# A change to a kernel

A Trainium2 kernel in raw Bass. Each change is traced through the code before it is run; then its result is given, and at the end why.

## The inputs

From the reference program:

~~~python
kernel_name = 'mk_macaron_d1_jaxref_r4_0318c1'
_drawn_inputs = setup_inputs
def setup_inputs(seed: int=0):
    np.random.seed(seed)
    _w = jnp.asarray
    def _L0_attn_setup():
        import jax, jax.numpy as jnp
        import numpy as np
        NUM_HEADS = 16
        ROPE_BASE = 10000.0
        QK_GAIN_INIT = 12.0
        EPS = 1e-06
        ROPE_MASK = jnp.asarray(np.tile([1.0, 0.0], NUM_HEADS // 2), dtype=jnp.float32)
        def _rope_cos_sin(seqlen, head_dim, dtype):
            half = head_dim // 2
            inv_freq = ROPE_BASE ** (-jnp.arange(0, half, dtype=jnp.float32) / half)
            theta = jnp.arange(seqlen, dtype=jnp.float32)[:, None] * inv_freq[None, :]
            return (jnp.cos(theta).astype(dtype), jnp.sin(theta).astype(dtype))
        def _apply_rope(t, cos, sin):
            d2 = t.shape[-1] // 2
            t1, t2 = (t[..., :d2], t[..., d2:])
            c = cos[None, :, None, :]
            s = sin[None, :, None, :]
            return jnp.concatenate([t1 * c - t2 * s, t1 * s + t2 * c], axis=-1)
        def _unit_norm(t):
            return t * jax.lax.rsqrt(jnp.sum(t * t, axis=-1, keepdims=True) + EPS)
        key = jax.random.key(seed)
        k0, k1, k2 = jax.random.split(key, 3)
        B, S, Dm = (2, 512, 512)
        x = jax.random.normal(k0, (B, S, Dm), dtype=jnp.float32)
        w_qkv = jax.random.normal(k1, (Dm, 3 * Dm), dtype=jnp.float32) * Dm ** (-0.5)
        w_out = jax.random.normal(k2, (Dm, Dm), dtype=jnp.float32) * Dm ** (-0.5)
        q_gain = jnp.full((NUM_HEADS,), QK_GAIN_INIT, dtype=jnp.float32)
        return {'x': x, 'w_qkv': w_qkv, 'w_out': w_out, 'q_gain': q_gain}
    _L0_attn_in = _L0_attn_setup()
    def _L0_ffn_setup():
        import jax, jax.numpy as jnp
        import numpy as np
        DIM_IN = 512
        DIM_HIDDEN = 2048
        key = jax.random.key(seed)
        k_x, k_g, k_u, k_d = jax.random.split(key, 4)
        s_in = 1.0 / np.sqrt(DIM_IN)
        s_hid = 1.0 / np.sqrt(DIM_HIDDEN)
        x = jax.random.normal(k_x, (4, 512, DIM_IN), dtype=jnp.float32)
        w_gate = jax.random.uniform(k_g, (DIM_HIDDEN, DIM_IN), jnp.float32, -s_in, s_in)
        w_up = jax.random.uniform(k_u, (DIM_HIDDEN, DIM_IN), jnp.float32, -s_in, s_in)
        w_down = jax.random.uniform(k_d, (DIM_IN, DIM_HIDDEN), jnp.float32, -s_hid, s_hid)
        return {'x': x, 'w_gate': w_gate, 'w_up': w_up, 'w_down': w_down}
    _L0_ffn_in = _L0_ffn_setup()
    _d = {'L0_attn_x': _L0_attn_in['x'], 'L0_attn_w_qkv': _L0_attn_in['w_qkv'], 'L0_attn_w_out': _L0_attn_in['w_out'], 'L0_attn_q_gain': _L0_attn_in['q_gain'], 'L0_ffn_w_gate': _L0_ffn_in['w_gate'], 'L0_ffn_w_up': _L0_ffn_in['w_up'], 'L0_ffn_w_down': _L0_ffn_in['w_down']}
    _x0 = _d['L0_attn_x']
    _d['L0_attn_x'] = jax.random.normal(jax.random.fold_in(jax.random.key(seed), 1), (8, 512, 512), dtype=_x0.dtype)
    del _x0
    return _d
def setup_inputs(seed=0):
    import zlib
    import numpy as np
    out = dict(_drawn_inputs(seed))
    spreads = {'L0_attn_q_gain': (12.0, 0.2)}
    factors = {}
    for name, (base, spread) in spreads.items():
        noise = np.random.default_rng([zlib.crc32(name.encode()), seed]).standard_normal(out[name].shape)
        drawn = base * np.exp(spread * noise) if base else spread * noise
        out[name] = jnp.asarray(drawn.astype(out[name].dtype))
    for name, factor in factors.items():
        out[name] = (out[name] * factor).astype(out[name].dtype)
    return out
~~~

## The kernel

This version passes the check below. Parts that the changes do not touch are left out, as marked.

~~~python
import concourse.bass as bass
from concourse import mybir
from concourse.alu_op_type import AluOpType as ALU
ACT = mybir.ActivationFunctionType
AX_X = mybir.AxisListType.X
RMAX = bass.bass_isa.ReduceOp.max
F32, F16, BF16, I32 = mybir.dt.float32, mybir.dt.float16, mybir.dt.bfloat16, mybir.dt.int32
P = 128
B, S, D, H = 8, 512, 512, 16
HD = D // H
HID = 2048
KC = D // P
TT = S // P
HC = HID // P
HH = H // 2
TH = S // 2
# ... lines 17 to 19 left out
VW = 2 * HD + 2
# ... lines 21 to 27 left out
def build(nc, x, w_qkv, w_out, q_gain, w_gate, w_up, w_down, rope, out):
    def sb(name, cols, dt):
        return nc.alloc_sbuf_tensor(name, [P, cols], dt)
    WG = sb("WG", 2 * KC * HID, F16)[:, :].rearrange("p (s k n) -> p s k n", s=2, k=KC)
    WU = sb("WU", 2 * KC * HID, F16)[:, :].rearrange("p (s k n) -> p s k n", s=2, k=KC)
    WD = sb("WD", 2 * HC * D, F16)[:, :].rearrange("p (s k n) -> p s k n", s=2, k=HC)
# ... lines 34 to 41 stand in the diff
    arena = sb("arena", at, F32)
    def words(name, first=0, n=None):
        a, size = place[name]
        n = size - first if n is None else n
        assert first + n <= size
        return arena[:, a + first:a + first + n]
    def halves(name, first=0, n=None):
        return words(name, first, n).bitcast(F16)
# ... lines 50 to 56 stand in the diff
    def YT(b, hf):
        return YT1[b % 2] if hf else YT0
    QT = halves("qt").rearrange("p (h n) -> p h n", h=HH)
    KT = halves("kt").rearrange("p (h n) -> p h n", h=HH)
    V = halves("v").rearrange("p (t h c) -> p t h c", t=TT, h=HH)
    P32 = words("work", 0, SW)
    PHI = halves("work", SW, SW // 2)
    PLO = halves("work", SW + SW // 2, SW // 2)
    Yf = words("work", 2 * SW, TT * P).rearrange("p (t h c) -> p t h c", t=TT, h=GH)
    qs = [words("work", D * i, D) for i in range(2)]
    qn = [words("work", 2 * D + D * i, D) for i in range(2)]
    ropeU = words("work", 4 * D, D // 2)
    ropeV = words("work", 4 * D + D // 2, D // 2)
    STK = halves("work", 5 * D, HH * ST).rearrange("p (h c) -> p h c", h=2 * HH)
    fH = [words("ffn", TH * i, TH) for i in range(2)]
# ... lines 72 to 78 stand in the diff
    RAWO = WQflat[:, 0:KC * D]
    ident = sb("ident", P, F32)
    ident16 = sb("ident16", P, F16)
    identb = sb("identb", P, BF16)
# ... lines 83 to 96 stand in the diff
    gpow = sb("gpow", 3, F32)
    grec = sb("grec", 3, F32)
    gscale = sb("gscale", 3, F32)
    unscale = sb("unscale", 4, F32)
    stat = sb("stat", 6 * TT, F32)
    mv = sb("mv", 2 * TT, F32)
    var2 = sb("var2", TT, F32)
    rstd = sb("rstd", TT, F32)
    mhalf = sb("mhalf", 2 * HH, F32)
    ss = sb("ss", 4 * HH, F32)
    ss2 = sb("ss2", 4 * HH, F32)
    rn = sb("rn", 4 * HH, F32)
    mneg = sb("mneg", TT * HH, F32)
    mst = sb("mst", TT * MR, F16)
    yrec = sb("yrec", GH * TT, F32)
    lnbias = sb("lnbias", 1, F32)
    psum = nc.alloc_psum_tensor("psum", [P, 8 * 512], F32)
    def ps(b, a=0, n=512):
        return psum[:, b * 512 + a:b * 512 + a + n]
    def ps16(b):
        return psum[:, b * 512:(b + 1) * 512].bitcast(F16)
    QSEG = {3: 0, 2: 512, 0: 896, 1: 1024}
    KSEG = {0: 0, 1: 512, 3: 896, 2: 1024}
    QBANKS, KBANKS = ((3,), (2, 0), (1,)), ((0,), (1, 3), (2,))
# ... lines 121 to 127 stand in the diff
        gu_ps tanh_done a_done gated h_hi h_lo down_done dve_chain pool_chain"""
    s = {n: nc.alloc_semaphore(n) for n in names.split()}
    STEPS = 2 * HC
    FFNS = [(0, 0), (1, 0), (0, 1)] + sum(([(b, 0), (b - 1, 1)] for b in range(2, B)), []) + [(B - 1, 1)]
    steps = [(b, f, i) for b, f in FFNS for i in range(STEPS)]
    place_of_step = {step: j for j, step in enumerate(steps)}
    def ffn_units(j):
        n = len(steps)
        down = [("down", j - 2)] if j >= 2 else []
        gate, up = ([[("gate", j)], [("up", j)]] if j < n else ([], []))
        i = steps[j - 2][2] if down else -1
        units = [gate, up, down] if i % HC == 0 else [down, gate, up]
# ... lines 140 to 142 left out
        if down and i % HC == HC - 1:
# ... lines 144 to 147 left out
    def order():
        o = []
        pieces = [piece for j in range(len(steps) + 2) for piece in ffn_units(j)]
        first_piece = {}
        for n, piece in enumerate(pieces):
# ... lines 153 to 192 stand in the diff
                    normalize(at[0] + LOAD, b + 2, 0, (2 * th, 2 * th + 1))
            if True:
                beside()
        def fill(n, light=True):
            if goal["count"] is not None:
                goal["count"] += n
                return
            now = max(at[0], goal["now"])
            goal["now"] = now + (goal["end"] - now) * n / goal["beats"]
# ... lines 202 to 218 stand in the diff
                if t < TT:
# ... lines 220 to 226 stand in the diff
                    fill(ENDS)
# ... lines 228 to 234 stand in the diff
        def maxima(b, hf, h, w):
            put(("scores max", b, hf, h))
            for bank in range(3):
                fill(w, False)
                put(("row max", b, hf, h, bank))
        def heads(b, hf, w):
            for h in range(GH):
# ... lines 242 to 248 stand in the diff
                put(("scores", b, hf, h), ("exp", b, hf, h, 0))
# ... lines 250 to 256 stand in the diff
                    put(("y out", b, hf, h - 1))
                fill(w)
                put(("exp high", b, hf, h, 1))
                if h:
                    put(("y norm", b, hf, h - 1))
                put(("exp low", b, hf, h, 0))
# ... lines 263 to 290 stand in the diff
                put(("out", b, t), ("out residual", b, t))
            fill(1)
            if goal["count"] is None:
                normalize(at[0], b, 2, (0, 1))
            put(("out part", b, TT - 1), ("out", b, TT - 1), ("out residual", b, TT - 1))
        def attention(b):
            for hf in range(2):
# ... lines 298 to 310 stand in the diff
            if at[0] == first_piece[0, 0, STEPS - 8]:
                normalize(at[0], 1, 0, range(TT))
        for b in range(B):
            if b:
                normalize(at[0], b - 1, 2, (2, 3))
            end = first_piece[b + 1, 0, STEPS - LEFT] if b + 1 < B else first_piece[b - 1, 1, STEPS - LEFT]
            goal["count"] = 0
            attention(b)
            goal.update(now=at[0], end=end, beats=goal["count"], count=None)
            attention(b)
        while at[0] < len(pieces):
            if at[0] == first_piece[B - 1, 1, 2]:
                normalize(at[0], B - 1, 2, (2, 3))
# ... lines 324 to 330 stand in the diff
    def xn_of(b, u, t):
        return t % 2 if (b, u) in ((0, 0), (B - 1, 2)) else 0
    def tile_no(b, hf, t):
        return (2 * b + hf) * TT + t
    def head_no(b, hf, h):
        return b * H + hf * HH + h
    def group_no(b, hf, g):
        return head_no(b, hf, g * GH) // GH
    def half_done(b, f, th):
        return ("out_ready" if f else "x1_done"), TT * b + 2 * th + 2
    def run(stages):
        for stage in ORDER:
            if stage[0] in stages:
                stages[stage[0]](*stage[1:])
    with nc.Block() as block:
        @block.sync
        def _(sp):
# ... lines 348 to 354 stand in the diff
                    sp.wait_ge(s["w_tr"], j - 3)
                sp.dma_start(RAW[j % 4], w.rearrange("(i p) d -> p i d", p=P)).then_inc(s[f"raw{j % 4}"], 16)
                if j >= 4:
                    t = j - 4
                    sp.dma_start(RAWD[t], w_down[t * P:(t + 1) * P, :]).then_inc(s["down_in"], 16)
            sp.dma_start(RAWQ, w_qkv.rearrange("(k p) n -> p k n", p=P)).then_inc(s["qkv_in"], 16)
# ... lines 361 to 377 stand in the diff
        def _(pool):
            n = [0]
            def link(ins):
                n[0] += 1
                ins.then_inc(s["pool_pro"], 1)
                pool.wait_ge(s["pool_pro"], n[0])
            for m in (ident, ident16, identb, maskq):
# ... lines 385 to 387 left out
            link(nc.gpsimd.memset(halves("v"), 1.0))
            for m in (ident, ident16, identb):
# ... lines 390 to 395 left out
            def wait(name, k):
                pool.wait_ge(s[name], k)
            turns = [0]
            def stats(b, u, t):
                wait("var_ready", place_of_norm[b, u, t] + 1)
                nc.gpsimd.tensor_tensor(rstd[:, t:t + 1], var2[:, t:t + 1], mhalf[:, 0:1], ALU.pow).then_inc(s["rstd_ready"], 1)
            def qkv_out(b, hf, t):
                c = slice(16 * (t % 2), 16 * (t % 2) + 16)
                wait("ssq_ready", tile_no(b, hf, t) + 1)
                nc.gpsimd.tensor_tensor(rn[:, c], ss2[:, c], mhalf[:, :], ALU.pow).then_inc(s["r_ready"], 1)
            def rotate(b, hf, t):
# ... lines 407 to 416 left out
                nc.gpsimd.tensor_tensor(W[:, :, hw:HD], ev[:, :, 0:hw], table(HD + hw, hw), ALU.mult).then_inc(s["pool_chain"], 1)
# ... lines 418 to 433 left out
            def pickers(*_):
                wait("wd_lo", 4)
# ... lines 436 to 441 left out
                nc.gpsimd.affine_select(out=krv, in_=krv, compare_op=ALU.is_ge, fill=0.0, base=1,
                                        pattern=[[0, 2], [2, GH], [0, S]], channel_multiplier=-1).then_inc(s["sel_done"], 1)
# ... lines 444 to 446 left out
        def _(act):
            def scale_rows(j):
                act.wait_ge(s["wsent"], j + 1)
                for i in range(4):
                    c, r = 4 * j + i, RAW[j % 4][:, i, :]
                    ins = nc.scalar.activation(r, r, ACT.Copy, scale=wscale[:, c:c + 1])
                ins.then_inc(s["wscaled"], 1)
            scale_rows(0)
            for j in range(8):
# ... lines 456 to 459 left out
                for k in range(KC):
                    nc.scalar.activation(W[:, 0, k, (j % 4) * 512:(j % 4 + 1) * 512], ps((j % 2) * 4 + k), ACT.Copy).then_inc(s["w_hi"], 1)
            act.wait_ge(s["scales"], 1)
            for q in range(4):
                nc.scalar.activation(WD[:, 0, 4 * q:4 * q + 4, :], WD32[:, 2048 * q:2048 * (q + 1)].rearrange("p (k n) -> p k n", n=D),
                                     ACT.Copy, scale=gscale[:, 0:1]).then_inc(s["wd_hi"], 1)
# ... lines 466 to 477 stand in the diff
                if t >= 2:
                    wait("st_lo", i - 1)
                nc.scalar.activation(qn[b2], ps(0), ACT.Square, scale=unscale[:, 1:2]).then_inc(s["sq_done"], 1)
                nc.scalar.activation(qs[b2], ps(0), ACT.Copy, scale=unscale[:, 1:2]).then_inc(s["qs_done"], 1)
            def v_out(b, hf, t):
                wait("v_ps", tile_no(b, hf, t) + 1)
                nc.scalar.activation(V[:, t, :, HD:2 * HD], ps(1, 0, 256).rearrange("p (h c) -> p h c", c=HD),
                                     ACT.Copy, scale=2.0 ** -17).then_inc(s["vhi_done"], 1)
            def stack(b, hf, t):
# ... lines 487 to 491 left out
                nc.scalar.activation(STK[:, :, 0:HD], q3, ACT.Copy)
                nc.scalar.activation(STK[:, 0:HH, HD:2 * HD], q3[:, 0:HH, :], ACT.Copy)
                nc.scalar.activation(STK[:, HH:2 * HH, 2 * HD:ST], q3[:, HH:2 * HH, :], ACT.Copy).then_inc(s["st_hi"], 1)
            def stack_out(b, hf, t):
                wait("qt_ps", tile_no(b, hf, t) + 1)
                nc.scalar.activation(QT[0:ST, :, t * P:(t + 1) * P], ps16(2)[0:ST, :].rearrange("p (h n) -> p h n", h=HH),
                                     ACT.Copy).then_inc(s["qt_ev"], 1)
            def max_rows(b, hf, g):
                wait("mt_ps", group_no(b, hf, g) + 1)
                nc.scalar.activation(QT[ST:ST + MR, g * GH, :], ps16(3)[ST:ST + MR, 0:S], ACT.Copy).then_inc(s["mt_copied"], 1)
            def exp(b, hf, h, m):
# ... lines 503 to 506 left out
                nc.scalar.activation(P32[:, c], ps(0, 0, SW)[:, c], ACT.Exp, bias=lnbias[:, 0:1], scale=hscale[:, c1:c1 + 1]).then_inc(s["exp_done"], 1)
            def exp_high(b, hf, h, m):
# ... lines 509 to 512 left out
                nc.scalar.activation(PHI[:, c], P32[:, c], ACT.Copy).then_inc(s["phi_done"], 1)
            def y_turn(b, hf, g):
                wait("yt_ps", group_no(b, hf, g) + 1)
                nc.scalar.activation(YT(b, hf)[:, 0, g, :], ps(3), ACT.Copy).then_inc(s["yt_hi"], 1)
            def gated(j):
                c = steps[j][2] % HC
                wait("gu_ps", j + 1)
                if j >= 2:
                    wait("h_lo", j - 1)
                nc.scalar.activation(fH[j % 2], ps(4 + j % 2, 0, TH), ACT.Tanh, scale=tscale[:, c:c + 1]).then_inc(s["tanh_done"], 1)
            def parts(j):
# ... lines 524 to 526 left out
                nc.scalar.activation(HP[j % 2][0], fH[j % 2], ACT.Copy).then_inc(s["h_hi"], 1)
            def weights(out_, k):
                if out_:
                    wait("scales", 2)
                    nc.scalar.activation(WO[:, 0], RAWO.rearrange("p (k n) -> p k n", k=KC), ACT.Copy, scale=gscale[:, 2:3]).then_inc(s["pro_hi"], 1)
                else:
                    wait("pro_lo", 1)
                    nc.scalar.activation(WQ[:, 0, k], RAWQ[:, k], ACT.Copy, scale=gscale[:, 1:2]).then_inc(s["pro_hi"], 1)
            run({"split": split, "qk out": qk_out, "v out": v_out, "stack": stack, "stack out": stack_out, "max rows": max_rows,
                 "weights": weights, "exp": exp, "exp high": exp_high, "y turn": y_turn, "gated": gated, "parts": parts})
        @block.vector
        def _(dve):
# ... lines 539 to 541 left out
                n[0] += 1
                ins.then_inc(s["dve_pro"], 1)
                dve.wait_ge(s["dve_pro"], n[0])
            def power_of_two(out, in_):
                link(V_.tensor_scalar(out, in_, LEAST, None, ALU.max))
# ... lines 547 to 553 stand in the diff
            link(V_.tensor_tensor(g4, g0, g3, ALU.mult))
            link(V_.tensor_scalar(hscale[:, :], g2, 2.0 ** -24, None, ALU.mult))
            def w_scales(j):
                c = slice(4 * j, 4 * j + 4)
                dve.wait_ge(s[f"raw{j % 4}"], 16 * (j // 4 + 1))
                link(V_.tensor_reduce(wmax[:, c], RAW[j % 4], AX_X, ALU.max, apply_absolute_value=True))
                power_of_two(wpow[:, c], wmax[:, c])
                link(V_.reciprocal(wrec[:, c], wpow[:, c]))
                V_.tensor_scalar(wscale[:, c], wrec[:, c], 2.0 ** 13, None, ALU.mult).then_inc(s["wsent"], 1)
            w_scales(0)
            w_scales(1)
            for j in range(8):
# ... lines 566 to 568 left out
                for k in range(KC):
                    dve.wait_ge(s["w_hi"], 4 * j + k + 1)
                    c = slice((j % 4) * 512, (j % 4 + 1) * 512)
                    V_.tensor_tensor(W[:, 1, k, c], ps((j % 2) * 4 + k), W[:, 0, k, c], ALU.subtract).then_inc(s["w_lo"], 1)
# ... lines 573 to 575 left out
            for m in range(16):
                q, t = m // 4, m % 4
                dve.wait_ge(s["dn_tr"], m + 1)
                ins = V_.tensor_tensor(WD32v[:, 4 * q:4 * q + 4, t * P:(t + 1) * P], ps(m % 8).rearrange("p (k n) -> p k n", n=P),
# ... lines 580 to 587 left out
            V_.tensor_scalar(gscale[:, 0:1], grec[:, 0:1], 2.0 ** 13, None, ALU.mult).then_inc(s["scales"], 1)
            dve.wait_ge(s["scales"], 1)
            for q in range(4):
                dve.wait_ge(s["wd_hi"], q + 1)
                V_.scalar_tensor_tensor(out=WD[:, 1, 4 * q:4 * q + 4, :].rearrange("p k n -> p (k n)"), in0=WD32[:, 2048 * q:2048 * (q + 1)], scalar=gscale[:, 0:1],
                                        in1=WD[:, 0, 4 * q:4 * q + 4, :].rearrange("p k n -> p (k n)"), op0=ALU.mult, op1=ALU.subtract).then_inc(s["wd_lo"], 1)
            pro_link = link
            links = [0]
            def wait(name, k):
                dve.wait_ge(s[name], k)
            def chained(ins):
                links[0] += 1
                ins.then_inc(s["dve_chain"], 1)
                wait("dve_chain", links[0])
            def stats(b, u, t):
                if u:
                    wait(f"x{u}_done", TT * b + t + 1)
                else:
                    wait(f"x_in{t // 2}", 16 * (b + 1))
                chained(V_.bn_stats(stat[:, 6 * t:6 * t + 6], X[b % 2][:, t, :]))
                chained(V_.bn_aggr(mv[:, 2 * t:2 * t + 2], stat[:, 6 * t:6 * t + 6]))
                V_.tensor_scalar(var2[:, t:t + 1], mv[:, 2 * t + 1:2 * t + 2], LN_EPS, 2.0 ** -18, ALU.add, ALU.mult).then_inc(s["var_ready"], 1)
            xn_reader = [None, None]
            def norm(b, u, t):
                k, i = place_of_norm[b, u, t], xn_of(b, u, t)
# ... lines 613 to 624 stand in the diff
                V_.scalar_tensor_tensor(out=fH[j % 2], in0=fH[j % 2], scalar=1.0, in1=g, op0=ALU.add, op1=ALU.mult).then_inc(s["a_done"], 1)
                wait("a_done", j + 1)
                V_.scalar_tensor_tensor(out=fH[j % 2], in0=fH[j % 2], scalar=2.0 ** -50, in1=u, op0=ALU.mult, op1=ALU.mult).then_inc(s["gated"], 1)
            def parts(j):
                wait("h_hi", j + 1)
                V_.tensor_tensor(HP[j % 2][1], fH[j % 2], HP[j % 2][0], ALU.subtract).then_inc(s["h_lo"], 1)
            def residual(j):
                b, f, i = steps[j]
                wait("down_done", j + 1)
                name, _ = half_done(b, f, i // HC)
                for t in (2 * (i // HC), 2 * (i // HC) + 1):
                    V_.scalar_tensor_tensor(out=X[b % 2][:, t, :], in0=ps(6 + t % 2), scalar=unscale[:, 0:1], in1=X[b % 2][:, t, :],
                                            op0=ALU.mult, op1=ALU.add).then_inc(s[name], 1)
            def qk_out(b, hf, t):
                c = slice(16 * (t % 2), 16 * (t % 2) + 16)
                wait("sq_done", tile_no(b, hf, t) + 1)
                chained(V_.tensor_reduce(ss[:, c], qn[t % 2].rearrange("p (h c) -> p h c", c=HD), AX_X, ALU.add))
                V_.tensor_scalar(ss2[:, c], ss[:, c], QK_EPS, 2.0 ** -24, ALU.add, ALU.mult).then_inc(s["ssq_ready"], 1)
            def v_out(b, hf, t):
                wait("vhi_done", tile_no(b, hf, t) + 1)
                V_.scalar_tensor_tensor(out=V[:, t, :, 0:HD], in0=ps(1, 0, 256).rearrange("p (h c) -> p h c", c=HD), scalar=2.0 ** -17,
                                        in1=V[:, t, :, HD:2 * HD], op0=ALU.mult, op1=ALU.subtract).then_inc(s["vlo_done"], 1)
            def unit(b, hf, t):
# ... lines 648 to 654 stand in the diff
                wait("st_hi", tile_no(b, hf, t) + 1)
                q3 = qn[t % 2].rearrange("p (h c) -> p h c", c=HD)
                V_.tensor_tensor(STK[:, 0:HH, 2 * HD:ST], q3[:, 0:HH, :], STK[:, 0:HH, 0:HD], ALU.subtract)
                V_.tensor_tensor(STK[:, HH:2 * HH, HD:2 * HD], q3[:, HH:2 * HH, :], STK[:, HH:2 * HH, 0:HD], ALU.subtract).then_inc(s["st_lo"], 1)
            def stack_out(b, hf, t):
                wait("kt_ps", tile_no(b, hf, t) + 1)
                V_.tensor_copy(KT[0:ST, :, t * P:(t + 1) * P], ps16(3)[0:ST, :].rearrange("p (h n) -> p h n", h=HH)).then_inc(s["kt_ev"], 1)
            mnegv = mneg[:, :].rearrange("p (t h) -> p t h", t=TT)
            mstv = mst[:, :].rearrange("p (t h c) -> p t h c", t=TT, c=2)
            def row_max(b, hf, h, bank):
                wait("s1_ps", 3 * head_no(b, hf, h) + bank + 1)
                for t in QBANKS[bank]:
                    ins = V_.tensor_reduce(mnegv[:, t, h:h + 1], ps(0, QSEG[t], (t + 1) * P), AX_X, ALU.max, negate=True)
                ins.then_inc(s["smax_done"], 1)
            def maxima(b, hf, g):
# ... lines 670 to 675 left out
                V_.scalar_tensor_tensor(out=mstv[:, :, :, 1], in0=src, scalar=2.0 ** -12, in1=mstv[:, :, :, 0], op0=ALU.mult, op1=ALU.subtract).then_inc(s["mst_done"], 1)
            def max_rows(b, hf, g):
                wait("mt_copied", group_no(b, hf, g) + 1)
                V_.tensor_copy(QT[ST:ST + MR, g * GH + 1:(g + 1) * GH, :],
                               QT[ST:ST + MR, g * GH, :].unsqueeze(1).broadcast_to([MR, GH - 1, S])).then_inc(s["mrow_done"], 1)
            def exp_low(b, hf, h, m):
                k, c = head_no(b, hf, h), PCOLS[m]
                wait("phi_done", 2 * k + m + 1)
                V_.tensor_tensor(PLO[:, c], P32[:, c], PHI[:, c], ALU.subtract).then_inc(s["plo_done"], 1)
# ... lines 685 to 697 left out
            def y_norm(b, hf, h):
                wait("y_read", head_no(b, hf, h) + 1)
                yv, rec = Yf[:, :, h % GH, :], yrec[:, h % GH * TT:(h % GH + 1) * TT]
                V_.tensor_tensor(yv, yv, rec.unsqueeze(2).broadcast_to([P, TT, HD]), ALU.mult).then_inc(s["ynorm_done"], 1)
            def y_turn(b, hf, g):
                wait("yt_hi", group_no(b, hf, g) + 1)
                V_.tensor_tensor(YT(b, hf)[:, 1, g, :], ps(3), YT(b, hf)[:, 0, g, :], ALU.subtract).then_inc(s["yt_lo"], 1)
            def out_residual(b, t):
                wait("op_ps", TT * b + t + 1)
                x_t = X[b % 2][:, t, :]
                V_.scalar_tensor_tensor(out=x_t, in0=ps(t % 3), scalar=unscale[:, 2:3], in1=x_t, op0=ALU.mult, op1=ALU.add).then_inc(s["x2_done"], 1)
            def magnitude(out_, k):
# ... lines 710 to 714 left out
            def scales(*_):
# ... lines 716 to 721 left out
                V_.tensor_scalar(gscale[:, 1:3], grec[:, 1:3], 2.0 ** 13, None, ALU.mult).then_inc(s["scales"], 1)
                wait("scales", 2)
            def weights(out_, k):
                wait("pro_hi", 1 if out_ else k + 2)
                W, raw, c = ((WO, RAWO, 2) if out_ else (WQ[:, :, k:k + 1], RAWQ[:, k], 1))
                V_.scalar_tensor_tensor(out=W[:, 1].rearrange("p k n -> p (k n)"), in0=raw, scalar=gscale[:, c:c + 1],
                                        in1=W[:, 0].rearrange("p k n -> p (k n)"), op0=ALU.mult, op1=ALU.subtract).then_inc(s["pro_lo"], 1)
# ... lines 729 to 733 left out
        def _(pe):
            T_ = nc.tensor
# ... lines 736 to 750 left out
            for m in range(16):
# ... lines 752 to 754 left out
                for i in range(4):
                    ins = T_.transpose(ps(m % 8, i * P, P), RAWD[t][:, (4 * q + i) * P:(4 * q + i + 1) * P], ident[:, :])
                ins.then_inc(s["dn_tr"], 1)
            pe.wait_ge(s["wd_lo"], 4)
            def wait(name, k):
                pe.wait_ge(s[name], k)
            reader = {2: None, 3: None}
            scored = [None]
            def take(bank, *last):
# ... lines 764 to 776 stand in the diff
                for kc in range(KC):
                    ins = three(ps(4 + j % 2, at, TH), lambda q: W[:, q, kc, c * P:(c + 1) * P],
                                lambda q: XT[b % 2][:, q, kc, th * TH:(th + 1) * TH], kc == 0, kc == KC - 1)
                return ins
            def gate(j):
                b, f, i = steps[j]
# ... lines 783 to 789 stand in the diff
            def down(j):
                c = steps[j][2] % HC
                wait("h_lo", j + 1)
                if j and c == 0:
                    b, f, i = steps[j - 1]
                    wait(*half_done(b, f, i // HC))
                for t in range(2):
                    ins = three(ps(6 + t), lambda q: HP[j % 2][q][:, t * P:(t + 1) * P], lambda q: WD[:, q, c, :], c == 0, c == HC - 1)
                ins.then_inc(s["down_done"], 1)
# ... lines 799 to 805 stand in the diff
                elif hf:
                    wait("phi_done", 2 * head_no(b, 1, 0))
                    reader[2] = None
                elif b:
                    wait("x2_done", TT * b)
                if i == 0:
                    wait("pro_lo", 1 + KC)
                    wait("sel_done", 1)
                for kc in range(KC):
                    ins = three(ps(0).rearrange("p (a n) -> p a n", a=2), lambda q: XT[b % 2][:, q, kc, t * P:(t + 1) * P],
                                lambda q: WQ[:, q, kc, 0:2 * D].rearrange("p (a n) -> p a n", a=2)[:, :, hf * 256:(hf + 1) * 256], kc == 0, kc == KC - 1)
                ins.then_inc(s["qk_ps"], 1)
                for kc in range(KC):
                    ins = three(ps(1, 0, 256), lambda q: XT[b % 2][:, q, kc, t * P:(t + 1) * P],
                                lambda q: WQ[:, q, kc, 2 * D + hf * 256:2 * D + (hf + 1) * 256], kc == 0, kc == KC - 1)
                ins.then_inc(s["v_ps"], 1)
            def stack_turn(b, hf, t):
# ... lines 823 to 832 left out
            def bank_free(bank):
                if scored[0]:
                    name, k = scored[0]
                    wait(name, 3 * k + bank + 1 if name == "smax_done" else 2 * k + min(bank, 1) + 1)
            def scores_max(b, hf, h):
# ... lines 838 to 856 left out
            def scores(b, hf, h):
# ... lines 858 to 870 left out
            def values(b, hf, h):
# ... lines 872 to 880 left out
            def y_turn(b, hf, g):
# ... lines 882 to 884 left out
                for t in range(TT):
                    ins = T_.transpose(ps(3, t * P, P), Yf[:, t].rearrange("p h c -> p (h c)"), ident[:, :])
                ins.then_inc(s["yt_ps"], 1)
            def out_chunks(b, t, chunks):
                for kc in chunks:
                    ins = three(ps(t % 3), lambda q: YT(b, kc // 2)[:, q, kc % 2, t * P:(t + 1) * P], lambda q: WO[:, q, kc, :], kc == 0, kc == KC - 1)
                return ins
            def out_part(b, t):
                if t == 3:
                    wait("x2_done", TT * b + 1)
                elif t == 0:
                    wait("yt_lo", group_no(b, 1, 1))
                    wait("phi_done", 2 * head_no(b + 1, 0, 0))
                out_chunks(b, t, range(KC - 1))
            def out_product(b, t):
                wait("yt_lo", group_no(b + 1, 0, 0))
# ... lines 901 to 907 stand in the diff
def rope_table():
    import numpy as np
    half = HD // 2
    freq = np.float32(10000.0) ** (-np.arange(half, dtype=np.float32) / np.float32(half))
    theta = np.arange(S, dtype=np.float32)[:, None] * freq[None, :]
    c, sn = np.cos(theta), np.sin(theta)
    return np.concatenate([c, c, -sn, sn], axis=1).astype(np.float32)
def kernel(**inputs):
# ... lines 916 to 920 left out
    for name in _INS:
        a = np.ascontiguousarray(inputs[name])
        arrays[f"in_{name}"] = a
        args.append(nc.dram_tensor(f"in_{name}", a.shape, F32, kind="ExternalInput").ap())
    arrays["rope_table"] = rope_table()
    args.append(nc.dram_tensor("rope_table", (S, 64), F32, kind="ExternalInput").ap())
    args.append(nc.dram_tensor("out", (B, S, D), F32, kind="ExternalOutput").ap())
# ... lines 928 to 930 left out
~~~

## The check

Each version is built for the chip and then run in the instruction-level simulator with its race detector on. The run must end, and the outputs must be finite and agree with the reference within bounds. A version can fail by a data race, a semaphore race, a deadlock, NaN or inf, wrong values, a read of memory that it has not written, or a refusal by the build. The simulator fills memory that was never written with NaN and refuses most reads of bytes that still belong to an earlier tile.

## Change 1, to the kernel above

~~~diff
--- before.py
+++ after.py
@@ -34,8 +34,8 @@
     WQ = sb("WQ", 2 * KC * 3 * D, F16)[:, :].rearrange("p (s k n) -> p s k n", s=2, k=KC)
     WO = sb("WO", 2 * KC * D, F16)[:, :].rearrange("p (s k n) -> p s k n", s=2, k=KC)
     at, place = 0, {}
-    for name, words in (("xa", TT * D), ("xt", KC * S), ("ffn", 2 * TH + 2 * TH), ("xn", D), ("qt", HH * S // 2),
-                        ("kt", HH * S // 2), ("xb", TT * D), ("v", TT * HH * VW // 2), ("work", 3332),
+    for name, words in (("xa", TT * D), ("xt", KC * S), ("ffn", 2 * TH + 2 * TH), ("xn", D + D // 2), ("qt", HH * S // 2),
+                        ("kt", HH * S // 2), ("xb", TT * D), ("v", TT * HH * VW // 2), ("work", 3336),
                         ("yt", S * 2), ("xt2", KC * S)):
         place[name] = (at, words)
         at += words
@@ -50,7 +50,8 @@
     xa = words("xa").rearrange("p (t d) -> p t d", t=TT)
     xb = words("xb").rearrange("p (t d) -> p t d", t=TT)
     X = [xa, xb]
-    xn = [words("xn"), words("qt", 0, D)]
+    xn = [words(n, D // 2, D) for n in ("xn", "qt")]
+    XH = [halves(n, 0, D).rearrange("p (s d) -> p s d", s=2) for n in ("xn", "qt")]
     XT = [halves(n).rearrange("p (s k n) -> p s k n", s=2, k=KC) for n in ("xt", "xt2")]
     YT0, YT1 = (halves("yt", 0, 2 * S).rearrange("p (s k n) -> p s k n", s=2, k=2),
                 [halves(n, 0, 2 * S).rearrange("p (s k n) -> p s k n", s=2, k=2) for n in ("xt", "xt2")])
@@ -72,7 +73,7 @@
     HP = [[halves("ffn", 2 * TH + TH * q + TH // 2 * i, TH // 2) for q in range(2)] for i in range(2)]
     RAW = [arena[:, 2048 * (i + 1):2048 * (i + 2)].rearrange("p (i d) -> p i d", i=4) for i in range(4)]
     WD32 = arena[:, 2048:2048 + HC * D]
-    assert place["v"][0] >= 2048 + HC * D and at - KC * 3 * D >= place["work"][0]
+    assert place["v"][0] >= 2048 + HC * D and at - KC * 3 * D >= place["work"][0] + 256
     RAWQ = arena[:, at - KC * 3 * D:at].rearrange("p (k n) -> p k n", k=KC)
     WDflat, WQflat = WD.rearrange("p s k n -> p (s k n)").bitcast(F32), WQ.rearrange("p s k n -> p (s k n)").bitcast(F32)
     RAWD = [WDflat[:, HID * i:HID * (i + 1)] for i in range(4)]
@@ -83,14 +84,13 @@
     maskq = sb("maskq", P, BF16)
     ropet = sb("ropet", TT * 64, F32)
     ropev = ropet[:, :].rearrange("p (t c) -> p t c", t=TT)
-    gain = sb("gain", 5 * H, F32)
+    gain = sb("gain", H, F32)
+    pro = words("work", 0, 256)
+    wmax, wpow, wrec, wscale = (pro[:, 32 * i:32 * i + 32] for i in range(4))
+    pgu = pro[:, 128:128 + HC]
+    gains = [pro[:, 144 + H * i:144 + H * (i + 1)] for i in range(4)] + [gain[:, :]]
     hscale = sb("hscale", H, F32)
-    wmax = sb("wmax", 32, F32)
-    wpow = sb("wpow", 32, F32)
-    wrec = sb("wrec", 32, F32)
-    wscale = sb("wscale", 32, F32)
     tscale = sb("tscale", HC, F32)
-    pgu = sb("pgu", HC, F32)
     qmax = sb("qmax", KC, F32)
     gmax = sb("gmax", 3, F32)
     gall = sb("gall", 3, F32)
@@ -121,7 +121,7 @@
     PCOLS = (slice(0, 512), slice(512, SW))
     names = """c_in raw0 raw1 raw2 raw3 down_in qkv_in out_in c_made wscaled wsent w_tr w_hi w_lo
         dn_tr dn_st gmax_in gmax_all scales wd_hi wd_lo sel_done pro_hi pro_lo dve_pro pool_pro
-        x_in0 x_in1 stored0 stored1 x1_done x2_done out_ready var_ready rstd_ready xn_done xt_ps xt_hi xt_lo
+        x_in0 x_in1 stored0 stored1 x1_done x2_done out_ready var_ready rstd_ready xn_done xn_hi xn_lo xt_in
         qk_ps v_ps qs_done sq_done vhi_done vlo_done ssq_ready r_ready qn_done rope_done
         st_hi st_lo qt_ps kt_ps qt_ev kt_ev s1_ps smax_done mst_done mt_ps mt_copied mrow_done
         s2_ps exp_done cut_done phi_done plo_done pv_ps y_read ynorm_done yt_ps yt_hi yt_lo op_ps
@@ -153,40 +153,42 @@
             for name, j in [stage for stage in piece if stage[0] == "gate"]:
                 first_piece[steps[j]] = n
         at, goal, seen = [0], {"count": None}, {}
-        side = []
-        turned, held = [], [False]
+        side, later = [], []
         def put(*stages):
             if goal["count"] is not None:
                 return
             for stage in stages:
                 seen[stage] = at[0]
                 o.append(stage)
-                held[0] = stage[0] == "values" or held[0] and stage[0] != "y out"
         def normalize(after, b, u, tiles):
             stage = {}
             for i, t in enumerate(tiles):
-                for n, name in zip(PACE, ("stats", "norm", "turn", "split")):
-                    stage.setdefault(3 * i + n, []).append((name, b, u, t))
+                for n, name in zip(PACE, ("stats", "norm", "split", "turn")):
+                    stage.setdefault(EACH * i + n, []).append((name, b, u, t))
             for n in range(max(stage) + 1):
-                side.append((after, sorted(stage.get(n, []), key=lambda x: ("split", "turn", "norm", "stats").index(x[0]))))
+                side.append((after, sorted(stage.get(n, []), key=lambda x: ("turn", "split", "norm", "stats").index(x[0]))))
         def beside():
-            if side and at[0] >= side[0][0] and not (held[0] and "turn" in [name for name, *_ in side[0][1]]):
-                _, stages = side.pop(0)
-                put(*stages)
-                turned[:] = [stage for stage in stages if stage[0] == "turn"]
+            if side and at[0] >= side[0][0]:
+                put(*side.pop(0)[1])
         def piece(light=True):
             if at[0] == len(pieces) or goal["count"] is not None:
                 return
             for name, j in [stage for stage in pieces[at[0]] if stage[0] == "gate"]:
                 b, f, i = steps[j]
-                while i % HC == 0 and ("split", b, 2 * f, 2 * (i // HC) + 1) not in seen:
+                while i % HC == 0 and ("turn", b, 2 * f, 2 * (i // HC) + 1) not in seen:
                     _, stages = side.pop(0)
                     put(*stages)
             put(*pieces[at[0]])
             at[0] += 1
+            if later and at[0] >= later[0][0]:
+                put(later.pop(0)[1])
             for name, j in [stage for stage in pieces[at[0] - 1] if stage[0] == "residual"]:
                 b, f, i = steps[j]
                 th = i // HC
+                if f:
+                    put(("store", b, th))
+                    if b + 2 < B:
+                        later.append((at[0] + 3, ("load", b + 2, th)))
                 if f == 0:
                     normalize(at[0] + 1, b, 1, (2 * th, 2 * th + 1))
                 elif b + 2 < B:
@@ -202,17 +204,13 @@
             goal["beats"] -= n
             while at[0] < round(goal["now"]):
                 piece(light)
-        def bank3(*stages):
-            while turned:
-                piece()
-            put(*stages)
         def until(stage):
             while stage not in seen and goal["count"] is None:
                 piece()
         def projections(b, hf):
             for t in range(TT + 1):
                 if t < TT:
-                    until(("split", b, 1, t))
+                    until(("turn", b, 1, t))
                     put(("qkv", b, hf, t))
                 if t:
                     put(("unit", b, hf, t - 1))
@@ -220,7 +218,7 @@
                     put(("qk out", b, hf, t))
                 fill(1)
                 if t == 0 and hf:
-                    bank3(("y turn", b, 0, 1))
+                    put(("y turn", b, 0, 1))
                 if t < TT:
                     put(("v out", b, hf, t))
                 if t == TT:
@@ -228,7 +226,7 @@
                 if t:
                     put(("stack", b, hf, t - 1))
                     fill(2)
-                    bank3(("stack turn", b, hf, t - 1), ("stack out", b, hf, t - 1))
+                    put(("stack turn", b, hf, t - 1), ("stack out", b, hf, t - 1))
                 else:
                     fill(1)
             fill(1)
@@ -242,7 +240,7 @@
                 maxima(b, hf, h, PRELUDE * w)
             put(("maxima", b, hf, 0))
             fill(1)
-            bank3(("max rows", b, hf, 0))
+            put(("max rows", b, hf, 0))
             fill(1)
             put(("max rows copy", b, hf, 0))
             for h in range(HH):
@@ -250,7 +248,7 @@
                 fill(w)
                 put(("exp", b, hf, h, 1))
                 if h:
-                    bank3(("values", b, hf, h - 1))
+                    put(("values", b, hf, h - 1))
                 fill(w)
                 put(("exp high", b, hf, h, 0))
                 if h:
@@ -263,28 +261,28 @@
                 fill(w, False)
                 put(("exp low", b, hf, h, 1))
                 if h == GH:
-                    bank3(("y turn", b, hf, 0))
+                    put(("y turn", b, hf, 0))
                 if h < GH:
                     maxima(b, hf, GH + h, w)
                     if h == GH - 1:
                         put(("maxima", b, hf, 1))
                         fill(1)
-                        bank3(("max rows", b, hf, 1))
+                        put(("max rows", b, hf, 1))
                         fill(1)
                         put(("max rows copy", b, hf, 1))
                 fill(w)
             fill(1)
             if hf == 0:
-                bank3(("values", b, hf, HH - 1))
+                put(("values", b, hf, HH - 1))
                 fill(1)
                 put(("y out", b, hf, HH - 1), ("y norm", b, hf, HH - 1))
         def out(b):
             put(("out part", b, 0))
-            bank3(("values", b, 1, HH - 1))
+            put(("values", b, 1, HH - 1))
             fill(1)
             put(("y out", b, 1, HH - 1), ("y norm", b, 1, HH - 1), ("out part", b, 1))
             fill(1)
-            bank3(("y turn", b, 1, 1))
+            put(("y turn", b, 1, 1))
             put(("out part", b, 2))
             fill(1)
             for t in range(TT - 1):
@@ -298,13 +296,13 @@
                 projections(b, hf)
                 heads(b, hf, SCARCE if b in (0, B - 1) else 1)
             out(b)
-        put(("stats", 0, 0, 0), ("stats", 0, 0, 1), ("norm", 0, 0, 0), ("turn", 0, 0, 0), ("norm", 0, 0, 1), ("split", 0, 0, 0),
-            ("turn", 0, 0, 1), ("split", 0, 0, 1))
+        put(("stats", 0, 0, 0), ("stats", 0, 0, 1), ("norm", 0, 0, 0), ("split", 0, 0, 0), ("turn", 0, 0, 0), ("norm", 0, 0, 1),
+            ("split", 0, 0, 1), ("turn", 0, 0, 1))
         normalize(2, 0, 0, (2, 3))
-        late = {4: ("magnitude", 0, 0), 5: ("magnitude", 0, 1), 6: ("magnitude", 0, 2), 7: ("magnitude", 0, 3), 8: ("magnitude", 1, 0),
+        late = {4: ("magnitude", 0, 0), 5: ("magnitude", 0, 1), 6: ("magnitude", 0, 2), 7: ("magnitude", 0, 3), 8: ("magnitude", 1, 0), 9: ("load second", 1, 0),
                 10: ("scales", 0, 0), 11: ("pickers", 0, 0), 12: ("weights", 1, 0), 14: ("weights", 0, 0), 15: ("weights", 0, 1),
                 16: ("weights", 0, 2), 17: ("weights", 0, 3)}
-        while ("split", 0, 1, 1) not in seen or at[0] < first_piece[1, 0, 0] - 12:
+        while ("turn", 0, 1, 1) not in seen or at[0] < first_piece[1, 0, 0] - 12:
             piece()
             if at[0] % 3 == 0 and at[0] // 3 in late:
                 put(late[at[0] // 3])
@@ -324,7 +322,7 @@
             piece()
         assert not side, side
         return o
-    LOAD, LEFT, PACE, PRELUDE, SCARCE, ENDS = 9, 3, (0, 2, 3, 4), 0.4, 0.8, 3
+    LOAD, LEFT, PACE, EACH, PRELUDE, SCARCE, ENDS = 9, 3, (0, 2, 3, 4), 5, 0.4, 0.8, 3
     ORDER = order()
     norms = [stage[1:] for stage in ORDER if stage[0] == "norm"]
     place_of_norm = {norm: k for k, norm in enumerate(norms)}
@@ -348,7 +346,7 @@
             def half_of(batch, th):
                 return batch[th * TH:(th + 1) * TH, :].rearrange("(t p) d -> p t d", p=P)
             sp.dma_start(ropev, rope.rearrange("(t p) c -> p t c", p=P)).then_inc(s["c_in"], 16)
-            sp.dma_start(gain[:, 0:H], q_gain.rearrange("(a n) -> a n", a=1).broadcast_to([P, H])).then_inc(s["c_in"], 16)
+            sp.dma_start(gains[0], q_gain.rearrange("(a n) -> a n", a=1).broadcast_to([P, H])).then_inc(s["c_in"], 16)
             for j in range(8):
                 w = (w_gate if j < 4 else w_up)[(j % 4) * 512:(j % 4 + 1) * 512, :]
                 if j >= 4:
@@ -361,17 +359,26 @@
             sp.dma_start(RAWO.rearrange("p (k n) -> p k n", k=KC), w_out.rearrange("(k p) n -> p k n", p=P)).then_inc(s["out_in"], 16)
             for th in range(2):
                 sp.dma_start(xa[:, 2 * th:2 * th + 2, :], half_of(x[0], th)).then_inc(s[f"x_in{th}"], 16)
-            sp.wait_ge(s["wd_lo"], 4)
-            sp.wait_ge(s["xn_done"], TT)
-            for th in range(2):
-                sp.dma_start(xb[:, 2 * th:2 * th + 2, :], half_of(x[1], th)).then_inc(s[f"x_in{th}"], 16)
-            for b in range(B):
+            def load_second(*_):
+                sp.wait_ge(s["wd_lo"], 4)
+                sp.wait_ge(s["xn_done"], TT)
                 for th in range(2):
-                    sp.wait_ge(s["out_ready"], TT * b + 2 * th + 2)
-                    sp.dma_start(half_of(out[b], th), X[b % 2][:, 2 * th:2 * th + 2, :]).then_inc(s[f"stored{th}"], 16)
-                    if b + 2 < B:
-                        sp.wait_ge(s[f"stored{th}"], 16 * (b + 1))
-                        sp.dma_start(X[b % 2][:, 2 * th:2 * th + 2, :], half_of(x[b + 2], th)).then_inc(s[f"x_in{th}"], 16)
+                    sp.dma_start(xb[:, 2 * th:2 * th + 2, :], half_of(x[1], th)).then_inc(s[f"x_in{th}"], 16)
+            def turn(b, u, t):
+                sp.wait_ge(s["xn_lo"], place_of_norm[b, u, t] + 1)
+                if u == 0 and b > 1:
+                    sp.wait_ge(s["gu_ps"], place_of_step[b - 2, 1, HC * (t // 2 + 1) - 1] + 1)
+                elif u == 2:
+                    sp.wait_ge(s["op_ps"], TT * (b + 1))
+                sp.dma_start_transpose(XT[b % 2][:, :, :, t * P:(t + 1) * P].rearrange("p s k n -> p (s k) n"),
+                                       XH[xn_of(b, u, t)].rearrange("p s d -> p (s d)")).then_inc(s["xt_in"], 16)
+            def store(b, th):
+                sp.wait_ge(s["out_ready"], TT * b + 2 * th + 2)
+                sp.dma_start(half_of(out[b], th), X[b % 2][:, 2 * th:2 * th + 2, :]).then_inc(s[f"stored{th}"], 16)
+            def load(b, th):
+                sp.wait_ge(s[f"stored{th}"], 16 * (b - 1))
+                sp.dma_start(X[b % 2][:, 2 * th:2 * th + 2, :], half_of(x[b], th)).then_inc(s[f"x_in{th}"], 16)
+            run({"store": store, "load": load, "load second": load_second, "turn": turn})
             for th in range(2):
                 sp.wait_ge(s[f"stored{th}"], 16 * B)
         @block.gpsimd
@@ -466,12 +473,9 @@
             def wait(name, k):
                 act.wait_ge(s[name], k)
             def split(b, u, t):
-                wait("xt_ps", place_of_norm[b, u, t] + 1)
-                if u == 0 and b > 1:
-                    wait("gu_ps", place_of_step[b - 2, 1, HC * (t // 2 + 1) - 1] + 1)
-                elif u == 2:
-                    wait("op_ps", TT * (b + 1))
-                nc.scalar.activation(XT[b % 2][:, 0, :, t * P:(t + 1) * P], ps(3).rearrange("p (k n) -> p k n", k=KC), ACT.Copy).then_inc(s["xt_hi"], 1)
+                wait("xn_done", place_of_norm[b, u, t] + 1)
+                i = xn_of(b, u, t)
+                nc.scalar.activation(XH[i][:, 0], xn[i], ACT.Copy).then_inc(s["xn_hi"], 1)
             def qk_out(b, hf, t):
                 i, b2 = tile_no(b, hf, t), t % 2
                 wait("qk_ps", i + 1)
@@ -547,7 +551,7 @@
                 link(V_.tensor_scalar(out.bitcast(I32), out.bitcast(I32), EXP_BITS, None, ALU.bitwise_and))
             link(V_.memset(lnbias[:, :], 14 * LN2))
             dve.wait_ge(s["c_in"], 32)
-            g0, g1, g2, g3, g4 = (gain[:, i * H:(i + 1) * H] for i in range(5))
+            g0, g1, g2, g3, g4 = gains
             link(V_.tensor_scalar(g1.bitcast(I32), g0.bitcast(I32), 0x7FFFFFFF, None, ALU.bitwise_and))
             power_of_two(g2, g1)
             link(V_.reciprocal(g3, g2))
@@ -613,12 +617,12 @@
                 wait("rstd_ready", k + 1)
                 if xn_reader[i]:
                     wait(*xn_reader[i])
-                xn_reader[i] = "xt_ps", k + 1
+                xn_reader[i] = "xt_in", 16 * (k + 1)
                 V_.tensor_scalar(xn[i], X[b % 2][:, t, :], mv[:, 2 * t:2 * t + 1], rstd[:, t:t + 1], ALU.subtract, ALU.mult).then_inc(s["xn_done"], 1)
             def split(b, u, t):
-                wait("xt_hi", place_of_norm[b, u, t] + 1)
-                xt = XT[b % 2][:, :, :, t * P:(t + 1) * P]
-                V_.tensor_tensor(xt[:, 1], ps(3).rearrange("p (k n) -> p k n", k=KC), xt[:, 0], ALU.subtract).then_inc(s["xt_lo"], 1)
+                wait("xn_hi", place_of_norm[b, u, t] + 1)
+                i = xn_of(b, u, t)
+                V_.tensor_tensor(XH[i][:, 1], xn[i], XH[i][:, 0], ALU.subtract).then_inc(s["xn_lo"], 1)
             def gated(j):
                 g, u = ps(4 + j % 2, 0, TH), ps(4 + j % 2, TH, TH)
                 wait("tanh_done", j + 1)
@@ -648,7 +652,7 @@
                 i, b2 = tile_no(b, hf, t), t % 2
                 wait("r_ready", i + 1)
                 wait("qs_done", i + 1)
-                chained(V_.tensor_tensor(rn[:, 16 * b2:16 * b2 + HH], rn[:, 16 * b2:16 * b2 + HH], gain[:, 4 * H + hf * HH:4 * H + (hf + 1) * HH], ALU.mult))
+                chained(V_.tensor_tensor(rn[:, 16 * b2:16 * b2 + HH], rn[:, 16 * b2:16 * b2 + HH], gain[:, hf * HH:(hf + 1) * HH], ALU.mult))
                 V_.tensor_tensor(qn[b2].rearrange("p (h c) -> p h c", c=HD), qs[b2].rearrange("p (h c) -> p h c", c=HD),
                                  rn[:, 16 * b2:16 * b2 + 16].unsqueeze(2).broadcast_to([P, 2 * HH, HD]), ALU.mult).then_inc(s["qn_done"], 1)
             def stack(b, hf, t):
@@ -764,13 +768,6 @@
                 if reader[bank]:
                     wait(*reader[bank])
                 reader[bank] = last
-            def turn(b, u, t):
-                k, bank = place_of_norm[b, u, t], 3
-                wait("xn_done", k + 1)
-                take(bank, "xt_lo", k + 1)
-                for kc in range(KC):
-                    ins = T_.transpose(ps(bank, kc * P, P), xn[xn_of(b, u, t)][:, kc * P:(kc + 1) * P], ident[:, :])
-                ins.then_inc(s["xt_ps"], 1)
             def half_product(j, W, at):
                 b, _, i = steps[j]
                 th, c = i // HC, i % HC
@@ -783,7 +780,7 @@
                 if j >= 2:
                     wait("gated", j - 1)
                 if i % HC == 0:
-                    wait("xt_lo", place_of_norm[b, 2 * f, 2 * (i // HC) + 1] + 1)
+                    wait("xt_in", 16 * (place_of_norm[b, 2 * f, 2 * (i // HC) + 1] + 1))
                 half_product(j, WG, 0)
             def up(j):
                 half_product(j, WU, TH).then_inc(s["gu_ps"], 1)
@@ -799,7 +796,7 @@
             def qkv(b, hf, t):
                 i = tile_no(b, hf, t)
                 if hf == 0:
-                    wait("xt_lo", place_of_norm[b, 1, t] + 1)
+                    wait("xt_in", 16 * (place_of_norm[b, 1, t] + 1))
                 if t:
                     wait("qs_done", i)
                     wait("vlo_done", i)
@@ -901,7 +898,7 @@
                 out_chunks(b, t, [KC - 1]).then_inc(s["op_ps"], 1)
                 if t == 2:
                     reader[2] = "x2_done", TT * b + 3
-            run({"turn": turn, "gate": gate, "up": up, "down": down, "qkv": qkv, "stack turn": stack_turn, "scores max": scores_max,
+            run({"gate": gate, "up": up, "down": down, "qkv": qkv, "stack turn": stack_turn, "scores max": scores_max,
                  "max rows": max_rows, "scores": scores, "values": values, "y turn": y_turn,
                  "out part": out_part, "out": out_product})
 _INS = ["L0_attn_x", "L0_attn_w_qkv", "L0_attn_w_out", "L0_attn_q_gain", "L0_ffn_w_gate", "L0_ffn_w_up", "L0_ffn_w_down"]
~~~

### Trace

1. The hunks, in order:
   - Arena: `xn` grows from 512 to 768 words, `work` from 3332 to 3336.
   - `xn` becomes words 256 to 768 of `xn` and `qt`. New `XH` is fp16 on words 0 to 512 of each.
   - The RAWQ assertion gains 256. The prologue scratch `wmax`, `wpow`, `wrec`, `wscale`, `pgu` and four gain rows move into `work`.
   - Semaphores: `xt_ps`, `xt_hi`, `xt_lo` go; `xn_hi`, `xn_lo`, `xt_in` come.
   - `order()`: "split" now precedes "turn"; the `held`/`turned`/`bank3` logic goes; `store`, `load` and `load second` become ordered stages; `EACH` is 5.
   - SP runs the stages, with `turn` as a `dma_start_transpose`.
   - ACT and DVE `split` write XH. `xn_reader` uses `xt_in`. The PE `turn` goes, and PE waits use `xt_in`.

2. Arena offsets in words: xa 0, xt 2048, ffn 4096, xn 5120, qt 5888, kt 7936, xb 9984, v 12032, work 13088, yt 16424, xt2 17448, end 19496. WD32 ends at 10240, below v. RAWQ starts at 19496 − 6144 = 13352, and 13088 + 256 = 13344, so the assertion holds with 8 words spare. All listed starts are multiples of 8 words, which suits the 32-byte rule for the transpose inside the arena.

3. Does the scratch in `work` die before attention writes it? `pro` covers 13088 to 13344, disjoint from RAWQ and WD32. The gain DMA fills `gains[0]` before `c_in` 32. `hscale` is formed in the prologue, and `unit` reads only the separate `gain`, which is `g4`. ACT writes `qs` at `work` much later. No printed reader survives that point.

4. XH inside its buffer: XH takes words 0 to 511 while xn takes 256 to 767, so the low half of XH (words 256 to 511) overlaps xn words 0 to 255. DVE `split` writes `XH[i][:, 1]` while reading `xn[i]`. Element e of the fp16 output sits at byte 1024 + 2e, and element e of the fp32 input at byte 1024 + 4e. The output never moves ahead of the read. Two tensor inputs exclude the 2-port modes, so the two-halves hazard does not arise, and an ascending loop is correct. The high half is words 0 to 255, disjoint from xn, and ACT finishes before `xn_hi` lets DVE begin.

5. Transpose shapes: input [128, 1024] fp16, output [128, 8, 128] through `p (s k) n`; the s stride is KC·S and the k stride S, so they merge. Column block s·4+k becomes XT[:, s, k, t·P + n], which is what the products read. The operand is 2 bytes wide, 128 partitions, SBUF destination, issued from SP. Only SP transposes, so there is one stream, as the Trainium skill's DMA page requires.

6. What did the removed PE turn order? For u=1, `stats` waits `x1_done`, which follows `down_done`, `h_lo` and the gate products reading that half of XT. For u=0, b>1, SP waits `gu_ps`; for u=2 it waits `op_ps` 4(b+1). The write-after-read cases on XT are covered.

7. Deadlock? `norm(b,2,·)` enters after ("out", b, 3), because `normalize` only queues entries and the puts follow at once. `load(b+2)` goes in 3 pieces after the store, while statistics start after 9. SP's first four turns precede `load second` at piece 27, whose `xn_done` 4 is reached by then. With a spacing of 5 and offsets 2, 3, 4, every norm stands after the previous turn. No cycle appears.

8. Single-buffer use of `xt_in`: with `xn_of` = 0, norm k+1 waits `xt_in` ≥ 16(k+1) before writing, and turn k+1 waits for `xn_lo` k+2. Only one transpose is in flight in the steady state, for example b=3, so its count is unambiguous.

9. Two-buffer use: `xn_of` gives t % 2 for (0,0) and (B−1,2). The opening order is norm 0, split 0, turn 0, norm 1, split 1, turn 1. Norm 1 uses slot 1, where `xn_reader[1]` is None, so it does not wait on `xt_in`. SP's turn 1 waits only `xn_lo` ≥ 2. Does anything make turn 1 wait for turn 0's completion? SP issues turn 0 and moves on; neither ACT `split` nor DVE `split` waits on `xt_in`. Turns 0 and 1 can be in flight together, both incrementing `xt_in`.

10. Norm 2 then waits `xt_in` ≥ 16 and overwrites slot 0. The Trainium skill's DMA page says that a DMA's 16 increments come from engines finishing independently, that issue on one queue is not completion order, and that two DMAs in flight on one semaphore let the later fill the earlier's count. So 16 may be, for example, 10 from turn 0 and 6 from turn 1, with slot 0 still being read. Norm 2 would write xn words 0 to 255, which are the low half of XH[0].

11. Could another wait close it? The first gate waits 32, but it is on PE, and norm 2 has no wait on that gate. `rstd_ready` and `var_ready` concern statistics only. Norm 3 waits 32 with turn 2 possibly in flight, and norm 4 waits 48 with turn 3 possibly in flight; these repeat the pattern. At (7,2), k differs but the pattern returns. Some other printed streams split their semaphores: `raw0` to `raw3` by slot, `x_in0`/`x_in1` and `stored0`/`stored1` by half.

12. Weighing: layout, shapes and ordering on XT close. The certain structural defect is the intermediate threshold on `xt_in` while two transposes share it, met first at norm (0,0,2). It is reported as a semaphore race, and the write to XH[0] it guards would be the consequent data race. The remaining doubts are whether the detector takes same-queue DMAs as ordered, and whether the builder accepts this transpose form. The forecast is a semaphore race.

Verdict before the run: it fails with a semaphore race (chance of passing: 24 in 100).

### Result

The version passed the check.

## Why change 1 passed

A near version failed with a semaphore race:

~~~text
SemaphoreRace: SP (I-80) increments semaphore 127:x_in1 from 16 to 32 and is not ordered after DVE (I-7782)'s wait for it >= 16, which can be met by SP (I-73) (incremented it to 16) and also by this update: on hardware the wait may pass after either.
~~~

From that version to this one:

~~~diff
--- before.py
+++ after.py
@@ -299,7 +299,6 @@
         put(("stats", 0, 0, 0), ("stats", 0, 0, 1), ("norm", 0, 0, 0), ("split", 0, 0, 0), ("turn", 0, 0, 0), ("norm", 0, 0, 1),
             ("split", 0, 0, 1), ("turn", 0, 0, 1))
-        put(("load second", 1, 0))
         normalize(2, 0, 0, (2, 3))
-        late = {4: ("magnitude", 0, 0), 5: ("magnitude", 0, 1), 6: ("magnitude", 0, 2), 7: ("magnitude", 0, 3), 8: ("magnitude", 1, 0),
+        late = {4: ("magnitude", 0, 0), 5: ("magnitude", 0, 1), 6: ("magnitude", 0, 2), 7: ("magnitude", 0, 3), 8: ("magnitude", 1, 0), 9: ("load second", 1, 0),
                 10: ("scales", 0, 0), 11: ("pickers", 0, 0), 12: ("weights", 1, 0), 14: ("weights", 0, 0), 15: ("weights", 0, 1),
                 16: ("weights", 0, 2), 17: ("weights", 0, 3)}
@@ -363,4 +362,5 @@
             def load_second(*_):
                 sp.wait_ge(s["wd_lo"], 4)
+                sp.wait_ge(s["xn_done"], TT)
                 for th in range(2):
                     sp.dma_start(xb[:, 2 * th:2 * th + 2, :], half_of(x[1], th)).then_inc(s[f"x_in{th}"], 16)
~~~

The easiest break is batch 1's load, which raises `x_in1` from 16 to 32 while DVE may still have to pass batch 0's `wait(f"x_in{t // 2}", 16 * (b + 1))` for tiles 2 and 3. `load_second` keeps `sp.wait_ge(s["xn_done"], TT)`. The fourth `xn_done` comes from a norm that stands on DVE after those statistics, so both waits have passed before SP issues the second load.

The near version lacks this line and has the load just after the first two turns. Its message names SP I-80 against DVE I-7782's wait, likely in `stats(0, 0, 2)`. `x_in0` was safe there: turn 1 waits `xn_lo` 2, which follows the statistics of tiles 0 and 1. The message names the missing order, of a later increment after a wait it could meet; an increment ordered after those that the wait counts would be safe too.

The shared `xt_in` closes too. Norm 2 waits 16, but side entries bring it in no earlier than four pieces. `gated(0)` likely precedes it on DVE; its exact place is in left-out lines. That stage follows `tanh_done`, `gu_ps` and `gate(0)`, whose wait is `xt_in` 32: both issued transposes in full. Turn 2 needs norm 2 first. The run was in the simulator; a chip was not run.

The trace in hindsight. The forecast failed at step 11: "it is on PE, and norm 2 has no wait on that gate." Only a direct wait was sought. The chain through `wait("tanh_done", j + 1)` in DVE's `gated`, ACT's `wait("gu_ps", j + 1)` and PE's gate wait of 32 was not followed. `normalize(2, 0, 0, (2, 3))` with `PACE` offset 2 for the norm would have suggested it.

Step 10's overwrite is therefore not supported, and step 11's repeats fall likewise: norm 3 waits a 32 already complete. The norm at place 4 waits 48 only after the first half's `residual`. PE's `down` for step 15 is issued after `gate(16)`, which waits 64. At (7,2), which step 11 also names, the norms of tiles 2 and 3 are queued only after the gate of step (7, 1, 0), which waits for the full count of turn (7, 2, 1); `gated` for that step likely stands before them on DVE, though its exact place is left out. Step 12's "certain" was unjustified.

Step 7 read `xn_done` 4 only as a deadlock question and did not see that it orders the `x_in1` increment.

To carry over. When transposes or loads share one counting semaphore, follow each intermediate wait back through earlier stages on the same engine to see whether the full count was already awaited. When a load moves in its queue, check which wait keeps its increment behind the older waits on that semaphore, or behind the increments that those waits count.
